# A change to a kernel

A Trainium2 kernel in raw Bass. Each change is traced through the code before it is run; then its result is given, and at the end why.

## The inputs

From the reference program:

~~~python
kernel_name = 'mk_sandwich_d1_jaxref_r8_4e29d8'
~~~

The reference program's inputs, by name, type and shape:

~~~text
L0_attn_x: float32 [16, 512, 128]
L0_attn_ln_w: float32 [4, 128]
L0_attn_ln_b: float32 [4, 128]
L0_attn_log_dt: float32 [4, 128]
L0_attn_A_re_log: float32 [4, 128, 32]
L0_attn_A_im: float32 [4, 128, 32]
L0_attn_C_re: float32 [4, 128, 32]
L0_attn_C_im: float32 [4, 128, 32]
L0_attn_D_skip: float32 [4, 128]
L0_attn_W_out: float32 [4, 256, 128]
L0_attn_b_out: float32 [4, 256]
L0_ffn_w1: float32 [8, 512, 128]
L0_ffn_w2: float32 [8, 128, 256]
L0_ffn_router_w: float32 [8, 128]
~~~

## The kernel

This version passes the check below. Parts that the changes do not touch are left out, as marked.

~~~python
import concourse.bass as bass
from concourse import mybir
from contextlib import ExitStack
P = 128
NL, H, N = 4, 128, 32
B, L = 16, 512
J = L // P
TILES = J * B
CHUNK = 16
CHUNKS = TILES // CHUNK
PART = 8
NORMS = TILES // PART
QUADS = TILES // 4
# ... lines 14 to 17 left out
UNITS = [range(q, q + 2) for q in range(0, QUADS - 2, 2)] + [range(QUADS - 2, QUADS - 1), range(QUADS - 1, QUADS)]
E, I = 8, 256
# ... lines 20 to 25 left out
XTS = [2 * P * tiles // XP + E for tiles in SEG_TILES]
FIRSTS = [sum(XTS[:g]) for g in range(SEGS)]
EXPERT_TILES = sum(XTS)
MOST_X = max(XTS)
UNROLL = 8
RING = 8
NA, NB = 16, 32
GROUP = 4
GROUPS = H // GROUP
SLOTS = 12
TOEP_SLOTS = SLOTS + 3
WORK_SLOTS = 8
SUM_GROUP, TURN_GROUP, BIAS_LAG = 5, 9, 11
KPAD = 128
KROW = KPAD + L
# ... lines 41 to 49 left out
TWO_PI = 6.283185307179586
TWO_PI_HI = 6.28125
TWO_PI_LO = TWO_PI - TWO_PI_HI
Z_SCALE = 1024.0
K_SCALE = 8192.0
W_SCALE = 256.0
# ... lines 56 to 61 stand in the diff
        self.eng, self.sem, self.base, self.n = eng, sem, base, 0
    def done(self, ins):
        ins.then_inc(self.sem, 1)
        self.n += 1
    def after(self):
        self.eng.wait_ge(self.sem, self.base + self.n)
def n_at(n):
    return n if isinstance(n, int) else EXPERT_TILES // 2
def tile_steps(eng, step):
    def straight(n, new_turn=False):
        step(n, n % RING, lambda o, d: (n + o) // d, new_turn)
    turns = (EXPERT_TILES - 1 - 6) // UNROLL
# ... lines 74 to 80 left out
def build(nc, x, a_re_log, a_im, c_re, c_im, log_dt, d_skip, ln_w, ln_b, w_out, b_rows, w1, w2, router, out):
    kd = nc.dram_tensor("kernels_dram", [NL, H, KROW, 2], F16)
# ... lines 83 to 85 left out
    with ctx:
        def sb(name, shape):
            return ctx.enter_context(nc.sbuf_tensor(name, shape, F32))
        def sem(name):
            return ctx.enter_context(nc.semaphore(name))
        psum = ctx.enter_context(nc.psum_tensor("bank", [P, 8, 512], F32))
        bank = [psum[:, i, :] for i in range(8)]
        hres = sb("hres", [P, TILES, H])
# ... lines 94 to 100 left out
        toep_flat = toep[:, 0:WORK_SLOTS].rearrange("p s g l -> p (s g l)")
# ... lines 102 to 112 left out
        mean_of, rstd_of, shift_of = (sb(name, [P, CHUNKS, CHUNK]) for name in ("mean_of", "rstd_of", "shift_of"))
# ... lines 114 to 116 left out
        ident = sb("ident", [P, P])
        wo_cur = sb("wo_cur", [P, 2 * H])
        w_cur = sb("w_cur", [P, H])
# ... lines 120 to 130 left out
        half_pi = sb("half_pi", [P, 1])
        def shift_part(p):
            return shift_of[:, p // 2, p % 2 * PART:(p % 2 + 1) * PART]
        def mean_part(p):
            return mean_of[:, p // 2, p % 2 * PART:(p % 2 + 1) * PART]
        def rstd_part(p):
            return rstd_of[:, p // 2, p % 2 * PART:(p % 2 + 1) * PART]
        def var_part(p):
            return var[:, p % 2 * PART:(p % 2 + 1) * PART]
        def gate_of(q):
            return psum[:, q % 2 * 2:q % 2 * 2 + 2, :].rearrange("p b (t n) -> p (b t) n", t=2)[:, :, H:2 * H]
        def value_of(q):
            return psum[:, q % 2 * 2:q % 2 * 2 + 2, :].rearrange("p b (t n) -> p (b t) n", t=2)[:, :, 0:H]
        def tiles_of(buf, quads):
            return buf[:, :, :].rearrange("p c t -> p (c t)")[:, quads[0] * 4:(quads[-1] + 1) * 4]
        par = ln_tmp[:, 4:12, :]
# ... lines 147 to 153 stand in the diff
        q_im = big(zbuf, H * NB, NB)
        ybuf_flat = toep[:, WORK_SLOTS:SLOTS].rearrange("p s g l -> p (s g l)")
# ... lines 156 to 169 stand in the diff
                     for half in (ln_tmp, sm) for at in range(0, CHUNK, 4)]
        unit_bufs = [ln_tmp[:, at:at + 4, :] for at in range(0, CHUNK, 4)]
        k_row = ln_tmp[:, 0:4, :].rearrange("p a h -> p (a h)")
        k_pair = k_row.bitcast(F16).rearrange("p (l k) -> p l k", k=2)
        k_sum = ln_tmp[:, 4:8, :].rearrange("p a h -> p (a h)")
        y_bias = ln_tmp[:, :, :].rearrange("p a h -> p (a h)").rearrange("p (j h t) -> p j h t", j=J, t=4)
        wo = sm[:, 12:14, :].rearrange("p a h -> p (a h)")
        b_rest = [sm[0:3, 2 * k:2 * k + 2, :].rearrange("p a h -> p (a h)") for k in range(3)]
        b_piece = sm[0:3, 6:9, :].rearrange("p a h -> p (a h)").bitcast(BF16).rearrange("p (k n) -> p k n", k=3)
        router_sb = sb("router_sb", [P, E])
# ... lines 180 to 210 left out
        n_tiles, ends, base = (part(E) for _ in range(3))
# ... lines 212 to 226 left out
        s_const, s_iota, s_sel = sem("const_ready"), sem("iota_ready"), sem("sel_ready")
        s_dve, s_lay_dve = sem("dve_steps"), sem("layer_dve_steps")
        s_act, s_wo = sem("act_steps"), sem("wo_ready")
        s_w_in, s_wo_in = sem("norm_weight_loaded"), sem("out_weights_loaded")
        s_k_row, s_k_sum, s_yb_ps, s_yb = (sem("k_row_loaded"), sem("k_sum_ready"),
                                                     sem("y_bias_psum"), sem("y_bias_ready"))
# ... lines 233 to 241 stand in the diff
        s_blk0 = sem("blk_zeroed")
        s_same0, s_same, s_bound_in, s_bound, s_pw, s_pwT, s_unscale = (
            sem("same_layer_zeroed"), sem("same_layer_ready"), sem("bound_terms"), sem("bound_psum"),
            sem("unscale_rows"), sem("unscale_psum"), sem("unscale_ready"))
# ... lines 246 to 252 stand in the diff
        s_yT, s_gelu, s_w, s_glu_in = sem("yT_done"), sem("gelu_done"), sem("w_done"), sem("glu_in")
        s_glu, s_hadd = sem("glu_done"), sem("h_added")
        s_x2, s_z2, s_z2T, s_z2sb = sem("x_reloaded"), sem("z2_ready"), sem("z2T_psum"), sem("z2T_ready")
        s_x1, s_bn2, s_z2_in, s_lead, s_lexp, s_weight = (sem("x1_ready"), sem("z2_stats_done"), sem("z2_norm_in"),
                                                         sem("logits_less_top"), sem("logits_exp"), sem("token_weights"))
# ... lines 258 to 261 left out
        s_scat = [sem(f"scattered{c}") for c in range(CHUNKS)]
        s_gath = [sem(f"gathered{p}") for p in range(NORMS)]
# ... lines 264 to 270 left out
        s_h_in, s_h = sem("first_norm_in"), sem("h_ready")
        s_res, s_out = sem("result_ready"), sem("out_stored")
        glu16 = glu_work.rearrange("p a b n -> p (a b n)").bitcast(F16).rearrange("p (s g l k) -> p s g l k", s=2, g=GROUP, k=2)
        def toep_slot(g):
            s = g % TOEP_SLOTS
            if s < SLOTS:
                return toep16[:, s]
            return glu16[:, s - SLOTS] if s < SLOTS + 2 else toep_last[:, :, :].bitcast(F16).rearrange("p g (l k) -> p g l k", k=2)
        block = ctx.enter_context(nc.Block())
        @block.sync
        def _(sp):
            sp.dma_start(par[:, 0, :], a_re_log).then_inc(s_par, 16)
            for layer in range(NL):
                sp.dma_start(par[layer * N:(layer + 1) * N, 1, :],
                             bass.AP(log_dt.tensor, layer * H, [[0, N], [1, H]])).then_inc(s_par, 16)
# ... lines 286 to 288 left out
            for k, row_of in ((7, d_skip),):
                for layer in range(NL):
                    sp.dma_start(par[layer * N:(layer + 1) * N, k, :],
                                 bass.AP(row_of.tensor, layer * H, [[0, N], [1, H]])).then_inc(s_scale, 16)
            sp.dma_start(hres[:, :, :], x).then_inc(s_x, 16)
            sp.dma_start(lnb[:, :], ln_b).then_inc(s_wts, 16)
            sp.dma_start(w_cur[:, :], bass.AP(ln_w.tensor, 0, [[0, P], [1, H]])).then_inc(s_w_in, 16)
            sp.dma_start(router_sb[:, :], router).then_inc(s_wts, 16)
            sp.wait_ge(s_const, 1)
            sp.dma_start(kd[:, :, 0:KPAD, :].rearrange("l h k i -> h l (k i)"),
                         zeros.bitcast(F16)).then_inc(s_kz, 16)
            for g in range(SEGS):
# ... lines 301 to 333 stand in the diff
            sp.wait_ge(s_bu, NL)
            sp.wait_ge(s_wo, 2 * NL)
            sp.dma_start(stage[0], w1[:, 0:E // 2, :]).then_inc(s_ew[0], 16)
            last_in_ybuf = max(g for g in range(GROUPS) if WORK_SLOTS <= g % TOEP_SLOTS < SLOTS)
            sp.wait_ge(s_conv, GROUPS + (NL - 1) * GROUPS + last_in_ybuf + 1)
            sp.dma_start(ybuf[:, :, :], x).then_inc(s_x2, 16)
            sp.wait_ge(s_conv, GROUPS + NL * GROUPS)
# ... lines 341 to 359 left out
            for g in range(SEGS):
                first, xt = FIRSTS[g], XTS[g]
# ... lines 362 to 380 left out
            for p in range(NORMS):
                tiles = slice(p * PART, (p + 1) * PART)
                sp.wait_ge(s_res, p + 1)
                sp.dma_start(out[:, tiles, :], hres[:, tiles, :]).then_inc(s_out, 16)
            sp.wait_ge(s_out, 16 * NORMS)
        @block.gpsimd
        def _(pool):
# ... lines 388 to 399 stand in the diff
                rows = slice(layer * N, (layer + 1) * N)
                nc.gpsimd.memset(same_layer[rows, rows], 1.0).then_inc(s_same, 1)
            pool.wait_ge(s_same, NL)
            pool.wait_ge(s_sel, 3)
            nc.gpsimd.affine_select(out=ident[:, :], in_=ident[:, :], compare_op=ALU.not_equal, fill=1.0,
# ... lines 405 to 428 stand in the diff
            def moments_of(steps, quads, stats, sums, diff, m2, s_in):
                n = len(quads) * 4
                first = quads[0] % 4 * 4
                at = slice(first, first + n)
                mean_u, rstd_u, shift_u = (tiles_of(buf, quads) for buf in (mean_of, rstd_of, shift_of))
                steps.done(G.tensor_tensor(sums[:, at, :], stats[:, at, 1:3], stats[:, at, 4:6], ALU.add))
                steps.done(G.tensor_tensor(diff[:, at], stats[:, at, 1], stats[:, at, 4], ALU.subtract))
                steps.after()
                steps.done(G.tensor_tensor(diff[:, at], diff[:, at], diff[:, at], ALU.mult))
                steps.done(G.tensor_scalar(m2[:, at], sums[:, at, 1], 4.0 / H, 4.0 * EPS, ALU.mult, ALU.add))
# ... lines 439 to 445 left out
            def weigh(layer):
                pool.wait_ge(s_w_in, (layer + 1) * 16)
                for g in range(GROUPS - 2):
                    pool.wait_ge(s_y, 4 + layer * GROUPS + g + 1)
# ... lines 450 to 460 left out
            pool.wait_ge(s_conv, GROUPS + NL * GROUPS)
            nc.gpsimd.iota(rank, pattern=[[-1, E]], base=E, channel_multiplier=0,
                           allow_small_or_imprecise_dtypes=True).then_inc(s_mc, 1)
            nc.gpsimd.iota(tile_no, pattern=[[1, MOST_X]], base=0, channel_multiplier=0,
                           allow_small_or_imprecise_dtypes=True).then_inc(s_mc, 1)
# ... lines 466 to 468 left out
            nc.gpsimd.affine_select(out=below, in_=all_ones, compare_op=ALU.is_gt, fill=0.0,
                                    base=0, pattern=[[1, P]], channel_multiplier=-1).then_inc(s_mc, 1)
# ... lines 471 to 493 left out
            def gather(p, k, at=0, n=PART, last_tile=None):
# ... lines 495 to 498 left out
                for t in range(p * PART + at, p * PART + at + n):
                    if last_tile is not None:
                        after_a_tile(last_tile)
                    nc.gpsimd.indirect_dma_start(
                        out=y_of(k, t)[:, 0, :], out_offset=None, in_=y_sorted[g][:, :],
                        in_offset=bass.IndirectOffsetOnAxis(ap=slot[:, k, t:t + 1], axis=0)).then_inc(s_gath[p], 16)
# ... lines 505 to 524 left out
            for p in range(NORMS - 2, NORMS):
                for k in range(2):
                    for at_t in range(0, PART, 4):
                        gather(p, k, at_t, 4)
                        if r < NORMS - 2:
                            last_root(r)
                            r += 1
            for r in range(NORMS - 2, NORMS):
                last_root(r)
        @block.scalar
        def _(act):
            A = nc.scalar.activation
            act.wait_ge(s_par, 16 * (4 + NL))
            A(sm[:, 0, :], par[:, 1, :], ACT.Exp).then_inc(s_exp1, 1)
# ... lines 539 to 581 stand in the diff
            act.wait_ge(s_unscale, 1)
            def normalize(q, base, unit, by_dve):
                act.wait_ge(s_norm_in, unit)
                if q >= len(norm_bufs):
                    act.wait_ge(s_z, base * QUADS + q - len(norm_bufs) + 1)
                rstd_q, shift_q = tiles_of(rstd_of, [q]), tiles_of(shift_of, [q])
                for k in range(4 - by_dve):
                    A(norm_bufs[q % len(norm_bufs)][:, :, k], hres[:, q * 4 + k, :], ACT.Identity,
                      scale=rstd_q[:, k:k + 1], bias=shift_q[:, k:k + 1]).then_inc(s_norm, 1)
            def high_part(q, base, norms, norms_dve, scale=2.0 * Z_SCALE):
                act.wait_ge(s_norm, norms)
                act.wait_ge(s_norm_dve, norms_dve)
                A(z_conv[:, q, :, :, 0], norm_bufs[q % len(norm_bufs)], ACT.Copy, scale=scale).then_inc(s_z1, 1)
# ... lines 595 to 600 left out
            def in_conv(layer):
                A(b_cur[:, :], lnb[:, bass.ds(layer, 1)], ACT.Copy, scale=Z_SCALE).then_inc(s_cur, 1)
                A(unscale_cur[:, :], unscale[:, bass.ds(layer, 1)], ACT.Copy).then_inc(s_cur, 1)
                act.wait_ge(s_yb_ps, layer + 1)
                A(y_bias.rearrange("p j h t -> p (j h) t"), bank[4].unsqueeze(2).to_broadcast([P, J * H, 4]), ACT.Copy).then_inc(s_yb, 1)
                act.wait_ge(s_wo_in, (layer + 1) * 16)
                for half, scale in ((0, 0.5), (1, 1.0)):
                    cols = slice(half * H, (half + 1) * H)
                    A(wo_cur[:, cols], wo[:, cols], ACT.Copy, scale=scale).then_inc(s_wo, 1)
                act.wait_ge(s_cur, (layer + 1) * 2)
            def glu_parts(layer):
                def gelu(q):
# ... lines 613 to 615 left out
                    A(g_act[:, q % 2, :, :], back, ACT.Gelu_apprx_tanh, scale=unscale_cur[:, 0:1]).then_inc(s_gelu, 1)
                def tanh(q):
                    act.wait_ge(s_w, layer * QUADS + q + 1)
                    act.wait_ge(s_glu, layer * QUADS + q + 1)
                    A(g_tanh[:, q % 2], gate_of(q), ACT.Tanh, scale=0.5).then_inc(s_glu_in, 1)
                return gelu, tanh
            with act.Fori(0, NL - 1) as layer:
# ... lines 623 to 625 left out
                def normalize_q(q):
                    unit = [q in quads for quads in UNITS].index(True)
# ... lines 628 to 646 left out
            def high_weights(i):
                act.wait_ge(s_ew[i], 16)
                if i == 0:
                    act.wait_ge(s_conv, GROUPS + NL * GROUPS)
                A(pair_of[i][:, 0], stage[i], ACT.Copy, scale=W_SCALE).then_inc(s_whi, 1)
            def normalize_h(q):
                act.wait_ge(s_norm_in, CHUNKS + (NL - 1) * len(UNITS) + q // 2 + 1)
# ... lines 654 to 656 left out
                for k in range(4):
                    A(unit_bufs[q % len(unit_bufs)][:, k, :], hres[:, q * 4 + k, :], ACT.Identity,
                      scale=rstd_q[:, k:k + 1], bias=shift_q[:, k:k + 1]).then_inc(s_norm, 1)
            def normalize_z2(q):
                act.wait_ge(s_z2_in, q // 2 + 1)
                rstd_q, shift_q = tiles_of(rstd_of, [q]), tiles_of(shift_of, [q])
                for k in range(4):
                    A(ybuf[:, q * 4 + k, :], hres[:, q * 4 + k, :], ACT.Identity,
                      scale=rstd_q[:, k:k + 1], bias=shift_q[:, k:k + 1]).then_inc(s_z2, 1)
            def z2T_copy(q):
                act.wait_ge(s_z2T, q + 1)
                A(z2T[:, q % 2, :], bank[4], ACT.Copy).then_inc(s_z2sb, 1)
# ... lines 669 to 682 left out
            A(logits, logits, ACT.Exp, scale=2.0).then_inc(s_lexp, 1)
            A(top[:, 1, :], top[:, 1, :], ACT.Exp, scale=2.0).then_inc(s_lexp, 1)
            def xT_high(n, k):
# ... lines 686 to 688 left out
                A(xT[:, k % 2, 0:XP], bank[k % 2][:, 0:XP], ACT.Copy, scale=2.0 * Z_SCALE).then_inc(s_xThi, 1)
            def step(n, k, div):
                if n_at(n) < EXPERT_TILES - 1:
                    xT_high(n + 1, k + 1)
                if n_at(n) < EXPERT_TILES:
                    act.wait_ge(s_hid, n + 1)
                    A(gate_act[:, k % 2, :], bank[2 + k % 2 * 2][:, :], ACT.Silu,
                      scale=1.0 / (Z_SCALE * W_SCALE)).then_inc(s_silu, 1)
                if n_at(n) >= 2:
# ... lines 698 to 702 left out
                    A(y_tile[:, m, :], bank[6 + m % 2][:, 0:2 * H], ACT.Copy,
                      scale=1.0 / (I_SCALE * W_SCALE)).then_inc(s_yout, 1)
                if n_at(n) < EXPERT_TILES:
                    act.wait_ge(s_inner, n + 1)
                    A(inner16[:, k % 4, 0, :], inner[:, k % 2, :], ACT.Copy,
                      scale=I_SCALE / (Z_SCALE * W_SCALE)).then_inc(s_ihi, 1)
            xT_high(0, 0)
            tile_steps(act, lambda n, k, div, _: step(n, k, div))
            for p in range(NORMS + 2):
                if p < NORMS:
                    if p == 0:
                        act.wait_ge(s_weight, 2)
                    act.wait_ge(s_gath[p], 16 * 2 * PART)
                    for t in range(PART):
                        y1 = y_of(0, p * PART, PART)[:, t, :]
                        A(y1, y1, ACT.Copy, scale=weight[:, 0, p * PART + t:p * PART + t + 1]).then_inc(s_w1y, 1)
                if p > 1:
                    act.wait_ge(s_last_in, p - 1)
                    for t in range(PART):
                        y1 = y_of(0, (p - 2) * PART, PART)[:, t, :]
                        A(y1, y1, ACT.Identity, scale=rstd_part(p - 2)[:, t:t + 1],
                          bias=shift_part(p - 2)[:, t:t + 1]).then_inc(s_last, 1)
        @block.tensor
        def _(pe):
            MM = nc.tensor.matmul
            pe.wait_ge(s_same, NL)
# ... lines 729 to 736 stand in the diff
            with pe.Fori(0, 4) as g2:
                for s in range(2):
                    pe.wait_ge(s_blk, (g2 * 2 + s + 1) * 2 * NL)
                    pe.wait_ge(s_ksb, g2 * 2 + s + 1)
                    MM(bank[s][0:NL * NA, :], d_sel[:, :, :].rearrange("p l a -> p (l a)"),
                       d_row[:, bass.ds((g2 * 2 + s) * 16, 16), :], start=True, stop=False)
                    for c in range(16):
                        for k, q in ((0, q_re), (1, q_im)):
                            last = MM(bank[s][0:NL * NA, c * NB:(c + 1) * NB],
                                      cp_blk[:, s, k, c, :, :].rearrange("p l a -> p (l a)"),
                                      q[:, bass.ds((g2 * 2 + s) * 16 + c, 1), :].rearrange("p a b -> p (a b)"),
                                      start=False, stop=(c == 15 and k == 1))
                    last.then_inc(s_kps, 1)
            pe.wait_ge(s_ones, 1)
            pe.sem_inc(s_conv, GROUPS)
            pe.wait_ge(s_wts, 16 * 2)
            def convolve(layer):
                pe.wait_ge(s_z, (layer + 1) * QUADS)
                for g in range(GROUPS):
                    users = len(range(g % TOEP_SLOTS, GROUPS, TOEP_SLOTS))
                    pe.wait_ge(s_toep[g % TOEP_SLOTS], (layer * users + g // TOEP_SLOTS + 1) * 16)
                    pe.wait_ge(s_y, layer * GROUPS + g + 1)
# ... lines 759 to 765 left out
                    last.then_inc(s_conv, 1)
# ... lines 767 to 771 left out
                pe.wait_ge(s_yfull, (layer + 1) * GROUPS)
# ... lines 773 to 861 left out
            def step(n, k, div, new_turn):
# ... lines 863 to 878 left out
                if n_at(n) >= 2:
# ... lines 880 to 886 left out
                    for t in range(2):
                        for piece in range(I // P):
                            for i, (px, pw) in enumerate(PARTS):
                                at_tok = piece * XP + t * P
                                last = MM(bank[6 + m % 2][:, t * H:(t + 1) * H], inner16[:, m % 4, px, at_tok:at_tok + P],
                                          w2_row[:, bass.ds(e + (pw * 2 + piece) * H, H)],
# ... lines 893 to 896 left out
        @block.vector
        def _(dve):
            V = nc.vector
            TT, STT, TS = V.tensor_tensor, V.scalar_tensor_tensor, V.tensor_scalar
# ... lines 901 to 918 stand in the diff
                if tiles is not None:
                    for k in range(CHUNK):
                        sp.done(V.bn_stats(stats[:, k, :], tiles(k)))
                sp.after()
                sp.done(TT(mean, stats[:, at, 1], stats[:, at, 4], ALU.add))
                sp.done(TT(diff[:, at], stats[:, at, 1], stats[:, at, 4], ALU.subtract))
                sp.done(TT(m2[:, at], stats[:, at, 2], stats[:, at, 5], ALU.add))
                sp.after()
                sp.done(TS(mean, mean, 0.5, None, ALU.mult))
                sp.done(STT(diff[:, at], diff[:, at], 0.25 / scale ** 2, diff[:, at], ALU.mult, ALU.mult))
                sp.done(TS(m2[:, at], m2[:, at], 1.0 / H / scale ** 2, EPS / scale ** 2, ALU.mult, ALU.add))
                sp.after()
                if roots is not None:
                    dve.wait_ge(s_rstd, roots)
                TT(var[:, at], m2[:, at], diff[:, at], ALU.add).then_inc(s_var, 1)
            def first_moments(i):
                which, c = FIRST_NORMS[i]
                if which == "h":
                    dve.wait_ge(s_h, (c + 1) * CHUNK)
                moments(st, lambda k: hres[:, c * CHUNK + k, :], mean_of[:, c], i if i > 0 else None,
                        scale=Z_SCALE if which == "h" else 1.0)
            def first_shift(c):
                dve.wait_ge(s_rstd, c + 1)
                STT(shift_of[:, c], mean_of[:, c], -1.0, rstd_of[:, c], ALU.mult, ALU.mult).then_inc(s_h_in, 1)
            st.done(V.memset(d_row, 0.0))
            dve.wait_ge(s_exp1, 2)
# ... lines 945 to 961 stand in the diff
            dve.wait_ge(s_e2, 3)
            st.done(TS(sm[:, 10, :], t, -1.0, 1.0, ALU.mult, ALU.add))
            st.after()
            st.done(V.reciprocal(sm[:, 10, :], sm[:, 10, :]))
            st.after()
            st.done(STT(sm[:, 11, :], t, 2.0, sm[:, 10, :], ALU.mult, ALU.mult))
            st.done(STT(sm[:, 14, :], sin_h, -2.0, sin_h, ALU.mult, ALU.mult))
# ... lines 969 to 1007 left out
            TT(sm[:, 0, :], sm[:, 14, :], sm[:, 15, :], ALU.add).then_inc(s_bound_in, 1)
# ... lines 1009 to 1011 left out
            st.done(TS(sm[:, 10, :], sm[:, 10, :], 1e-30, None, ALU.max))
# ... lines 1013 to 1015 left out
            TS(sm[:, 0, :], sm[:, 10, :], 1.0 / (K_SCALE * Z_SCALE), None, ALU.mult).then_inc(s_pw, 1)
            st.done(V.reciprocal(sm[:, 14, :], sm[:, 10, :]))
            st.after()
            st.done(STT(sm[:, 11, :], sm[:, 14, :], K_SCALE, sm[:, 11, :], ALU.mult, ALU.mult))
            st.done(STT(sm[:, 13, :], sm[:, 14, :], K_SCALE, sm[:, 13, :], ALU.mult, ALU.mult))
# ... lines 1021 to 1039 stand in the diff
                rstd_q, shift_q = tiles_of(rstd_of, [q]), tiles_of(shift_of, [q])
                for k in range(4 - by_dve, 4):
                    TS(norm_bufs[q % len(norm_bufs)][:, :, k], hres[:, q * 4 + k, :], rstd_q[:, k:k + 1],
                       shift_q[:, k:k + 1], ALU.mult, ALU.add).then_inc(s_norm_dve, 1)
            def low_part(q, i, scale=2.0 * Z_SCALE):
                dve.wait_ge(s_z1, i + 1)
                hi, lo = (z_conv[:, q, :, :, k] for k in range(2))
# ... lines 1047 to 1082 stand in the diff
                if q > 1:
                    low_part(q - 2, q - 2, 1.0)
            LAYER_STEPS = 12
            dve.sem_inc(s_y, 4)
            def in_conv(layer):
                sp = Steps(dve, s_lay_dve, layer * LAYER_STEPS)
                def reduce(g):
                    dve.wait_ge(s_conv, GROUPS + layer * GROUPS + g + 1)
                    V.tensor_reduce(y_conv[:, :, g].rearrange("p q c t -> p c q t"),
                                    bank[g % 4][:, :].rearrange("p (c q t k) -> p c q t k", c=GROUP, t=4, k=2),
                                    AX.X, ALU.add).then_inc(s_y, 1)
                def bias(g):
                    if g >= GROUPS - 2:
                        dve.wait_ge(s_w_in, (layer + 1) * 16)
                        dve.wait_ge(s_y, 4 + layer * GROUPS + g + 1)
# ... lines 1098 to 1101 left out
                    else:
                        dve.wait_ge(s_yw, layer * (GROUPS - 2) + g + 1)
# ... lines 1104 to 1106 left out
                    TT(y, y, b, ALU.add).then_inc(s_yfull, 1)
                def kernel_sum():
                    dve.wait_ge(s_k_row, (layer + 1) * 16)
# ... lines 1110 to 1114 left out
                    TS(k_sum, k_sum, b_cur[:, 0:1], None, ALU.mult).then_inc(s_k_sum, 1)
                def bias_rows():
                    dve.wait_ge(s_brow, (layer + 1) * 16)
# ... lines 1118 to 1129 left out
                    STT(bu_cur[:, :], b_piece[:, 2], ident[0:3, 2:3], b_rest[2], ALU.mult, ALU.add).then_inc(s_bu, 1)
# ... lines 1131 to 1148 left out
            def glu_parts(layer):
                def glu(q):
                    dve.wait_ge(s_glu_in, layer * QUADS + q + 1)
                    STT(g_out[:, q % 2], g_tanh[:, q % 2], 1.0, value_of(q), ALU.add, ALU.mult).then_inc(s_glu, 1)
                def residual(q):
                    dve.wait_ge(s_glu, 2 + layer * QUADS + q + 1)
                    h4 = hres[:, q * 4:(q + 1) * 4, :]
                    TT(h4, g_out[:, q % 2], h4, ALU.add).then_inc(s_hadd, 1)
                    dve.wait_ge(s_hadd, layer * QUADS + q + 1)
                    if q >= 4:
                        dve.wait_ge(s_norm_in, CHUNKS + layer * len(UNITS) + unit_of(q - 4) + 1)
                    for k in range(4):
                        V.bn_stats(stats[:, q % 4 * 4 + k, :], hres[:, q * 4 + k, :]).then_inc(s_bn, 1)
                return glu, residual
            with dve.Fori(0, NL - 1) as layer:
                in_conv(layer)
                glu, residual = glu_parts(layer)
                def normalize_q(q):
                    dve.wait_ge(s_norm_in, CHUNKS + layer * len(UNITS) + unit_of(q) + 1)
# ... lines 1168 to 1190 left out
            def add_x(q):
# ... lines 1192 to 1195 left out
                STT(hres[:, tiles, :], unit_bufs[q % len(unit_bufs)], 2.0, ybuf[:, tiles, :], ALU.mult, ALU.add).then_inc(s_x1, 1)
# ... lines 1197 to 1199 left out
                for k in range(4):
                    V.bn_stats(z2_stats[:, q % 4 * 4 + k, :], hres[:, q * 4 + k, :]).then_inc(s_bn2, 1)
            def low_weights(i):
                dve.wait_ge(s_whi, i + 1)
                STT(pair_of[i][:, 1], stage[i], W_SCALE, pair_of[i][:, 0], ALU.mult, ALU.subtract).then_inc(s_wlo, 1)
            def choose(c):
# ... lines 1206 to 1211 left out
                V.tensor_copy(logits[:, tiles, :], bank[5][:, 0:CHUNK * E].rearrange("p (t e) -> p t e", e=E)).then_inc(s_lread, 1)
# ... lines 1213 to 1232 left out
                TT(mask[:, 0:CHUNK], hot_of[:, 0, 0:CHUNK], hot_of[:, 1, 0:CHUNK], ALU.add).then_inc(s_mask, 1)
            def leads():
                TT(logits, logits, top[:, 0, :].unsqueeze(2).to_broadcast([P, TILES, E]), ALU.subtract).then_inc(s_lead, 1)
                TT(top[:, 1, :], top[:, 1, :], top[:, 0, :], ALU.subtract).then_inc(s_lead, 1)
            def token_weights():
# ... lines 1238 to 1240 left out
                V.reciprocal(weight[:, 0, :], total).then_inc(s_weight, 1)
# ... lines 1242 to 1357 left out
~~~

## The check

Each version is built for the chip and then run in the instruction-level simulator with its race detector on. The run must end, and the outputs must be finite and agree with the reference within bounds. A version can fail by a data race, a semaphore race, a deadlock, NaN or inf, wrong values, a read of memory that it has not written, or a refusal by the build. The simulator fills memory that was never written with NaN and refuses most reads of bytes that still belong to an earlier tile.

## Change 1, to the kernel above

~~~diff
--- before.py
+++ after.py
@@ -56,6 +56,7 @@
 I_SCALE = 16.0
 ROUND = 12582912.0
 PI = 3.1415925
+TURN = 6.283185
 FIRST_NORMS = [(which, c) for which in "xh" for c in range(TILES // CHUNK)]
 class Steps:
     def __init__(self, eng, sem, base=0):
@@ -147,7 +148,7 @@
         sm = sb("sm", [P, 16, H])
         d_row = glu_work[:].rearrange("p a b n -> p (a b n)").rearrange("p (h b) -> p h b", h=H)
         d_sel = sb("d_sel", [P, NL, NA])
-        iota = sb("iota", [P, NB + NA])
+        iota = sb("iota", [P, NB])
         def big(buf, at, n):
             return buf[:, at:at + H * n].rearrange("p (h n) -> p h n", h=H)
         q_re = big(zbuf, 0, NB)
@@ -156,14 +157,12 @@
         cp_re = big(ybuf_flat, 0, NA)
         cp_im = big(ybuf_flat, H * NA, NA)
         q_ang = big(ybuf_flat, 2 * H * NA, NB)
-        q_cnt = big(toep_flat, 6 * H * NA, NB)
+        q_mag = big(toep_flat, 6 * H * NA, NB)
         p_ang = big(toep_flat, 0, NA)
         p_cnt = big(toep_flat, H * NA, NA)
         p_mag = big(toep_flat, 2 * H * NA, NA)
         p_sin = big(toep_flat, 3 * H * NA, NA)
-        p_t1 = big(toep_flat, 4 * H * NA, NA)
-        p_t2 = big(toep_flat, 5 * H * NA, NA)
-        cp_blk = toep_flat[:, 6 * H * NA:8 * H * NA].rearrange("p (s k c l a) -> p s k c l a", s=2, k=2, c=16, l=NL)
+        cp_blk = toep_flat[:, 4 * H * NA:6 * H * NA].rearrange("p (s k c l a) -> p s k c l a", s=2, k=2, c=16, l=NL)
         k_sb = q_ang[0:NL * NA].bitcast(F16).rearrange("p h (b k) -> p h b k", k=2)
         zeros = ln_tmp[:, 0:4, :]
         norm_bufs = [half[:, at:at + 4, :].rearrange("p t h -> p (t h)").rearrange("p (h t) -> p h t", t=4)
@@ -233,9 +232,9 @@
         s_brow, s_bu, s_cur = sem("b_row_loaded"), sem("bu_ready"), sem("layer_columns_ready")
         s_yw, s_yfull = sem("y_weighted"), sem("y_biased")
         s_bn, s_moment = sem("bn_stats_done"), sem("moment_steps")
-        s_exp1, s_small, s_pmag, s_pcyc = sem("exp_small"), sem("small_ready"), sem("p_mag_in"), sem("p_cycles")
+        s_exp1, s_small, s_pcyc = sem("exp_small"), sem("small_ready"), sem("p_cycles")
         s_e2 = sem("act_small_done")
-        s_qmag_in, s_pmag_done, s_qmag_done = sem("q_mag_in"), sem("p_mag_done"), sem("q_mag_done")
+        s_pmag_done, s_qmag_done = sem("p_mag_done"), sem("q_mag_done")
         s_qcyc, s_ptrig, s_qtrig = sem("q_cycles"), sem("p_trig"), sem("q_trig")
         s_cp, s_qready, s_dpad = sem("cp_ready"), sem("q_ready"), sem("dpad_ready")
         s_blk, s_kps, s_ksb = sem("blk_staged"), sem("kernel_psum"), sem("kernel_evacuated")
@@ -246,7 +245,7 @@
         s_norm_in, s_norm, s_norm_dve, s_z1 = (sem("norm_in"), sem("normalized"), sem("normalized_by_dve"), sem("z_high"))
         s_ones = sem("ones_ready")
         s_k1 = sem("kernel_high")
-        s_kd, s_kz = sem("kernels_stored"), sem("pad_stored")
+        s_kd0, s_kd, s_kz = sem("first_kernels_stored"), sem("kernels_stored"), sem("pad_stored")
         s_var, s_rstd = sem("ln_var"), sem("ln_rstd")
         s_toep = [sem(f"toep_loaded{s}") for s in range(TOEP_SLOTS)]
         s_z, s_conv, s_y = sem("z_ready"), sem("conv_done"), sem("y_ready")
@@ -301,33 +300,43 @@
                 sp.dma_start(z_sorted[g][:, :].rearrange("(p n k) h -> p n (k h)", p=P, k=4),
                              ln_tmp[:, 0:4, :].rearrange("p a h -> p (a h)").unsqueeze(1)
                              .to_broadcast([P, XTS[g] * XP // P // 4, 4 * H])).then_inc(s_fill, 16)
-            sp.wait_ge(s_ksb, 2 + H // 16)
-            for layer in range(NL):
-                sp.dma_start(kd[layer, :, KPAD:KROW, :].rearrange("h (a b) k -> a h (b k)", b=NB),
-                             k_sb[layer * NA:(layer + 1) * NA].rearrange("p h b k -> p h (b k)")).then_inc(s_kd, 16)
-            sp.wait_ge(s_kd, 16 * NL)
-            sp.wait_ge(s_kz, 16)
-            def load_kernels(layer):
-                for g in range(GROUPS):
-                    s = g % TOEP_SLOTS
-                    if g == TOEP_SLOTS:
-                        sp.wait_ge(s_z, (layer + 1) * QUADS)
-                        sp.dma_start(k_row, bass.AP(kd, layer * (H * KROW * 2) + KPAD * 2, [[KROW * 2, P], [1, 2 * L]])
-                                     .bitcast(F32)).then_inc(s_k_row, 16)
-                        sp.dma_start(wo, bass.AP(w_out.tensor, layer * (2 * H), [[NL * 2 * H, P], [1, 2 * H]])).then_inc(s_wo_in, 16)
-                        sp.dma_start(b_rest[0], bass.AP(b_rows.tensor, layer * (2 * H), [[0, 3], [1, 2 * H]])).then_inc(s_brow, 16)
-                    last_user = g - TOEP_SLOTS if g >= TOEP_SLOTS else max(range(s, GROUPS, TOEP_SLOTS)) - GROUPS
-                    if SLOTS <= g < SLOTS + 2 and not (isinstance(layer, int) and layer == 0):
-                        sp.wait_ge(s_hadd, layer * QUADS)
-                        if g == SLOTS:
-                            sp.dma_start(w_cur[:, :], bass.AP(ln_w.tensor, layer * H, [[0, P], [1, H]])).then_inc(s_w_in, 16)
-                    else:
-                        sp.wait_ge(s_conv, layer * GROUPS + (GROUPS + last_user + 1))
-                    first = KPAD - (P - 1)
-                    src = bass.AP(kd, layer * (H * KROW * 2) + (g * GROUP * KROW + first) * 2,
-                                  [[2, P], [KROW * 2, GROUP], [1, 2 * L]])
-                    sp.dma_start(toep_slot(g).rearrange("p g l k -> p g (l k)"), src).then_inc(s_toep[s], 16)
-            load_kernels(0)
+            def load_group(layer, g):
+                s = g % TOEP_SLOTS
+                if g == TOEP_SLOTS:
+                    sp.wait_ge(s_z, (layer + 1) * QUADS)
+                    sp.dma_start(k_row, bass.AP(kd, layer * (H * KROW * 2) + KPAD * 2, [[KROW * 2, P], [1, 2 * L]])
+                                 .bitcast(F32)).then_inc(s_k_row, 16)
+                    sp.dma_start(wo, bass.AP(w_out.tensor, layer * (2 * H), [[NL * 2 * H, P], [1, 2 * H]])).then_inc(s_wo_in, 16)
+                    sp.dma_start(b_rest[0], bass.AP(b_rows.tensor, layer * (2 * H), [[0, 3], [1, 2 * H]])).then_inc(s_brow, 16)
+                last_user = g - TOEP_SLOTS if g >= TOEP_SLOTS else max(range(s, GROUPS, TOEP_SLOTS)) - GROUPS
+                if SLOTS <= g < SLOTS + 2 and not (isinstance(layer, int) and layer == 0):
+                    sp.wait_ge(s_hadd, layer * QUADS)
+                    if g == SLOTS:
+                        sp.dma_start(w_cur[:, :], bass.AP(ln_w.tensor, layer * H, [[0, P], [1, H]])).then_inc(s_w_in, 16)
+                else:
+                    sp.wait_ge(s_conv, layer * GROUPS + (GROUPS + last_user + 1))
+                first = KPAD - (P - 1)
+                src = bass.AP(kd, layer * (H * KROW * 2) + (g * GROUP * KROW + first) * 2,
+                              [[2, P], [KROW * 2, GROUP], [1, 2 * L]])
+                sp.dma_start(toep_slot(g).rearrange("p g l k -> p g (l k)"), src).then_inc(s_toep[s], 16)
+            def load_kernels(layer, first=0):
+                for g in range(first, GROUPS):
+                    load_group(layer, g)
+            KERNEL_GROUPS = H // 16
+            EARLY = 4
+            for kg in range(KERNEL_GROUPS):
+                sp.wait_ge(s_ksb, 2 + kg + 1)
+                for layer in range(NL):
+                    sp.dma_start(kd[layer, kg * 16:(kg + 1) * 16, KPAD:KROW, :].rearrange("h (a b) k -> a h (b k)", b=NB),
+                                 k_sb[layer * NA:(layer + 1) * NA, kg * 16:(kg + 1) * 16].rearrange("p h b k -> p h (b k)")
+                                 ).then_inc(s_kd0 if kg == 0 else s_kd, 16)
+                if kg == 1:
+                    sp.wait_ge(s_kz, 16)
+                    sp.wait_ge(s_kd0, 16 * NL)
+                    for g in range(EARLY):
+                        load_group(0, g)
+            sp.wait_ge(s_kd, 16 * NL * (KERNEL_GROUPS - 1))
+            load_kernels(0, EARLY)
             with sp.Fori(1, NL - 1) as layer:
                 load_kernels(layer)
             load_kernels(NL - 1)
@@ -388,12 +397,11 @@
             nc.gpsimd.memset(ln_tmp[:, 0:4, :], 0.0).then_inc(s_const, 1)
             nc.gpsimd.iota(iota[:, 0:NB], pattern=[[1, NB]], base=0, channel_multiplier=0,
                            allow_small_or_imprecise_dtypes=True).then_inc(s_iota, 1)
-            nc.gpsimd.iota(iota[:, NB:NB + NA], pattern=[[NB, NA]], base=0, channel_multiplier=0,
-                           allow_small_or_imprecise_dtypes=True).then_inc(s_iota, 1)
             nc.gpsimd.memset(ident[:, :], 0.0).then_inc(s_sel, 1)
             nc.gpsimd.memset(d_sel[:, :, :], 0.0).then_inc(s_sel, 1)
             nc.gpsimd.memset(neg_half[:, :], -0.5).then_inc(s_sel, 1)
             nc.gpsimd.memset(half_pi[:, :], TWO_PI / 4).then_inc(s_iota, 1)
+            nc.gpsimd.memset(cp_blk, 0.0).then_inc(s_blk0, 1)
             nc.gpsimd.memset(same_layer, 0.0).then_inc(s_same0, 1)
             pool.wait_ge(s_same0, 1)
             for layer in range(NL):
@@ -405,24 +413,10 @@
                                     base=0, pattern=[[-1, P]], channel_multiplier=1).then_inc(s_sel, 1)
             nc.gpsimd.affine_select(out=d_sel[:, :, 0:1], in_=d_sel[:, :, 0:1], compare_op=ALU.not_equal, fill=1.0,
                                     base=0, pattern=[[-N, NL], [0, 1]], channel_multiplier=1).then_inc(s_sel, 1)
-            pool.wait_ge(s_small, 1)
-            pool.wait_ge(s_iota, 2)
-            nc.gpsimd.tensor_tensor(p_mag, sm[:, 1, :].unsqueeze(2).to_broadcast([P, H, NA]),
-                                    iota[:, NB:NB + NA].unsqueeze(1).to_broadcast([P, H, NA]), ALU.mult).then_inc(s_pmag, 1)
-            nc.gpsimd.tensor_tensor(q_re, sm[:, 1, :].unsqueeze(2).to_broadcast([P, H, NB]),
-                                    iota[:, 0:NB].unsqueeze(1).to_broadcast([P, H, NB]), ALU.mult).then_inc(s_qmag_in, 1)
             def root(i, rstd=rstd[:, :], var=var[:, :]):
                 pool.wait_ge(s_var, i + 1)
                 nc.gpsimd.tensor_tensor(rstd, var, neg_half[:, 0:var.shape[1]], ALU.pow).then_inc(s_rstd, 1)
-            for i in range(2):
-                root(i, rstd_of[:, FIRST_NORMS[i][1]])
-            pool.wait_ge(s_qmag_done, 1)
-            pool.wait_ge(s_qtrig, 2)
-            nc.gpsimd.tensor_tensor(q_re, q_re, q_cnt, ALU.mult).then_inc(s_qready, 1)
-            nc.gpsimd.tensor_tensor(q_im, q_im, q_cnt, ALU.mult).then_inc(s_qready, 1)
-            pool.wait_ge(s_qready, 2)
-            nc.gpsimd.memset(cp_blk, 0.0).then_inc(s_blk0, 1)
-            for i in range(2, 2 * CHUNKS):
+            for i in range(2 * CHUNKS):
                 root(i, rstd_of[:, FIRST_NORMS[i][1]])
             G = nc.gpsimd
             MOMENT_STEPS = 7 * len(UNITS)
@@ -539,43 +533,59 @@
             A(sm[:, 2, :], par[:, 0, :], ACT.Exp).then_inc(s_exp1, 1)
             act.wait_ge(s_small, 1)
             A(sm[:, 3, :], sm[:, 1, :], ACT.Tanh, scale=0.5).then_inc(s_exp1, 1)
-            act.wait_ge(s_pmag, 1)
-            A(p_mag, p_mag, ACT.Exp).then_inc(s_pmag_done, 1)
-            act.wait_ge(s_qmag_in, 1)
-            act.wait_ge(s_qcyc, 1)
-            A(q_cnt, q_re, ACT.Exp).then_inc(s_qmag_done, 1)
-            act.wait_ge(s_iota, 3)
-            act.wait_ge(s_pcyc, 2)
+            for a in range(NA):
+                A(p_mag[:, :, a], sm[:, 1, :], ACT.Exp, scale=float(NB * a)).then_inc(s_pmag_done, 1)
+            for b in range(NB):
+                A(q_mag[:, :, b], sm[:, 1, :], ACT.Exp, scale=float(b)).then_inc(s_qmag_done, 1)
+            act.wait_ge(s_iota, 2)
+            act.wait_ge(s_pcyc, 1)
             A(sm[:, 5, :], sm[:, 4, :], ACT.Sin).then_inc(s_e2, 1)
             A(sm[:, 6, :], sm[:, 4, :], ACT.Sin, scale=0.5).then_inc(s_e2, 1)
             A(sm[:, 7, :], sm[:, 4, :], ACT.Abs).then_inc(s_act, 1)
-            A(p_sin, p_ang, ACT.Sin).then_inc(s_ptrig, 1)
+            act.wait_ge(s_pcyc, 2)
+            A(p_sin, p_ang, ACT.Sin, scale=-TURN).then_inc(s_ptrig, 1)
+            act.wait_ge(s_act, 1)
+            A(sm[:, 8, :], sm[:, 7, :], ACT.Sin, bias=half_pi[:, 0:1], scale=-1.0).then_inc(s_e2, 1)
             act.wait_ge(s_ptrig, 1)
             A(p_ang, p_ang, ACT.Abs).then_inc(s_act, 1)
             act.wait_ge(s_act, 2)
-            A(sm[:, 8, :], sm[:, 7, :], ACT.Sin, bias=half_pi[:, 0:1], scale=-1.0).then_inc(s_e2, 1)
-            A(p_cnt, p_ang, ACT.Sin, bias=half_pi[:, 0:1], scale=-1.0).then_inc(s_ptrig, 1)
-            act.wait_ge(s_qcyc, 2)
-            A(q_im, q_ang, ACT.Sin, scale=-1.0).then_inc(s_qtrig, 1)
+            A(p_cnt, p_ang, ACT.Sin, bias=half_pi[:, 0:1], scale=-TURN).then_inc(s_ptrig, 1)
+            act.wait_ge(s_qcyc, 1)
+            A(q_im, q_ang, ACT.Sin, scale=TURN).then_inc(s_qtrig, 1)
             act.wait_ge(s_qtrig, 1)
             A(q_ang, q_ang, ACT.Abs).then_inc(s_act, 1)
             act.wait_ge(s_act, 3)
-            act.wait_ge(s_qmag_done, 1)
-            A(q_re, q_ang, ACT.Sin, bias=half_pi[:, 0:1], scale=-1.0).then_inc(s_qtrig, 1)
-            act.wait_ge(s_cp, 1)
-            act.wait_ge(s_blk0, 1)
-            for g in range(H // 16):
+            A(q_re, q_ang, ACT.Sin, bias=half_pi[:, 0:1], scale=-TURN).then_inc(s_qtrig, 1)
+            def block(g):
                 act.wait_ge(s_kps, g + 1)
                 for layer in range(NL):
                     rows = slice(layer * N, (layer + 1) * N)
                     for k, src in ((0, cp_re), (1, cp_im)):
                         A(cp_blk[rows, g % 2, k, :, layer, :], src[rows, g * 16:(g + 1) * 16, :],
                           ACT.Copy).then_inc(s_blk, 1)
-                act.wait_ge(s_h_in, g // 2 + 1)
+            def first_normal(p):
+                act.wait_ge(s_h_in, p // 2 + 1)
                 for k in range(PART):
-                    tile = hres[:, g * PART + k, :]
-                    A(tile, tile, ACT.Identity, scale=rstd_part(g)[:, k:k + 1],
-                      bias=shift_part(g)[:, k:k + 1]).then_inc(s_h, 1)
+                    tile = hres[:, p * PART + k, :]
+                    A(tile, tile, ACT.Identity, scale=rstd_part(p)[:, k:k + 1],
+                      bias=shift_part(p)[:, k:k + 1]).then_inc(s_h, 1)
+            first_normal(0)
+            first_normal(1)
+            act.wait_ge(s_cp, 1)
+            act.wait_ge(s_blk0, 1)
+            for g in range(3):
+                block(g)
+            first_normal(2)
+            block(3)
+            block(4)
+            first_normal(3)
+            block(5)
+            block(6)
+            first_normal(4)
+            block(7)
+            for p in range(5, NORMS):
+                first_normal(p)
+            act.wait_ge(s_kps, 2 + H // 16)
             act.wait_ge(s_wts, 16 * 2)
             act.wait_ge(s_pwT, 1)
             A(unscale[:, :], bank[3][:, 0:P:N], ACT.Copy).then_inc(s_unscale, 1)
@@ -729,8 +739,8 @@
             pe.wait_ge(s_bound_in, 1)
             MM(bank[2][:, 0:H], same_layer, sm[:, 0, :], start=True, stop=True).then_inc(s_bound, 1)
             pe.wait_ge(s_pw, 1)
+            pe.wait_ge(s_sel, 5)
             nc.tensor.transpose(bank[3][:, 0:P], sm[:, 0, :], ident[:, :]).then_inc(s_pwT, 1)
-            pe.wait_ge(s_sel, 5)
             pe.sem_inc(s_kps, 2)
             pe.wait_ge(s_dpad, 1)
             pe.wait_ge(s_qready, 2)
@@ -901,18 +911,21 @@
             dve.sem_inc(s_ksb, 2)
             dve.sem_inc(s_glu, 2)
             st = Steps(dve, s_dve)
-            def turns(ang, cnt, after_count=None):
+            def turn_off(out, ang, cnt):
                 st.done(TS(cnt, ang, 1.0 / TWO_PI, ROUND, ALU.mult, ALU.add))
                 st.after()
                 st.done(TS(cnt, cnt, ROUND, None, ALU.subtract))
                 st.after()
-                st.done(STT(ang, cnt, -TWO_PI_HI, ang, ALU.mult, ALU.add))
-                st.after()
-                st.done(STT(ang, cnt, -TWO_PI_LO, ang, ALU.mult, ALU.add))
-                st.after()
-                if after_count is not None:
-                    dve.sem_inc(after_count, 1)
-                return TS(ang, ang, PI, -PI, ALU.min, ALU.max)
+                st.done(STT(out, cnt, -TWO_PI_HI, ang, ALU.mult, ALU.add))
+                st.after()
+                st.done(STT(out, cnt, -TWO_PI_LO, out, ALU.mult, ALU.add))
+                st.after()
+            def part_of_turn(ang, cnt, unit, n):
+                st.done(TT(ang, over(unit, n), iota[:, 0:n].unsqueeze(1).to_broadcast([P, H, n]), ALU.mult))
+                st.after()
+                st.done(TS(cnt, ang, ROUND, None, ALU.add))
+                st.after()
+                return STT(ang, cnt, ROUND, ang, ALU.subtract, ALU.subtract)
             def over(v, n):
                 return v.unsqueeze(2).to_broadcast([P, H, n])
             def moments(sp, tiles, mean=mean[:, :], roots=None, at=slice(0, CHUNK), scale=1.0):
@@ -945,17 +958,19 @@
             STT(sm[:, 1, :], sm[:, 2, :], -1.0, sm[:, 0, :], ALU.mult, ALU.mult).then_inc(s_small, 1)
             st.done(TT(sm[:, 9, :], par[:, 2, :], sm[:, 0, :], ALU.mult))
             st.after()
-            st.done(V.tensor_copy(sm[:, 4, :], sm[:, 9, :]))
-            dve.wait_ge(s_iota, 3)
-            st.done(TT(p_ang, over(sm[:, 9, :], NA), iota[:, NB:NB + NA].unsqueeze(1).to_broadcast([P, H, NA]), ALU.mult))
-            st.done(TT(q_ang, over(sm[:, 9, :], NB), iota[:, 0:NB].unsqueeze(1).to_broadcast([P, H, NB]), ALU.mult))
-            st.after()
-            turns(sm[:, 4, :], sm[:, 10, :]).then_inc(s_pcyc, 1)
-            turns(p_ang, p_cnt).then_inc(s_pcyc, 1)
-            turns(q_ang, q_cnt, s_qcyc).then_inc(s_qcyc, 1)
+            turn_off(sm[:, 11, :], sm[:, 9, :], sm[:, 10, :])
+            TS(sm[:, 4, :], sm[:, 11, :], PI, -PI, ALU.min, ALU.max).then_inc(s_pcyc, 1)
+            st.done(TS(sm[:, 14, :], sm[:, 11, :], 1.0 / TWO_PI, None, ALU.mult))
+            st.done(TS(sm[:, 12, :], sm[:, 11, :], float(NB), None, ALU.mult))
+            st.after()
+            turn_off(sm[:, 13, :], sm[:, 12, :], sm[:, 10, :])
+            st.done(TS(sm[:, 15, :], sm[:, 13, :], 1.0 / TWO_PI, None, ALU.mult))
+            st.after()
+            dve.wait_ge(s_iota, 2)
+            part_of_turn(p_ang, cp_re, sm[:, 15, :], NA).then_inc(s_pcyc, 1)
+            part_of_turn(q_ang, q_re, sm[:, 14, :], NB).then_inc(s_qcyc, 1)
             dve.wait_ge(s_x, 16)
             first_moments(0)
-            first_moments(1)
             t, sin_y, sin_h, cos_y, e_re, e_im = (sm[:, k, :] for k in (3, 5, 6, 8, 12, 13))
             aim = par[:, 2, :]
             dve.wait_ge(s_exp1, 3)
@@ -1021,19 +1036,25 @@
             STT(d_row[:, :, 0:1], sm[:, 14, :].unsqueeze(2), K_SCALE, par[:, 7, :].unsqueeze(2),
                 ALU.mult, ALU.mult).then_inc(s_dpad, 1)
             st.after()
-            dve.wait_ge(s_pmag_done, 1)
+            first_shift(0)
+            dve.wait_ge(s_pmag_done, NA)
             dve.wait_ge(s_ptrig, 2)
             st.done(TT(p_cnt, p_cnt, p_mag, ALU.mult))
             st.done(TT(p_sin, p_sin, p_mag, ALU.mult))
             st.after()
             c_r, c_i = over(sm[:, 11, :], NA), over(sm[:, 13, :], NA)
-            st.done(TT(p_t1, c_r, p_cnt, ALU.mult))
-            st.done(TT(p_t2, c_i, p_sin, ALU.mult))
-            st.done(TT(p_ang, c_r, p_sin, ALU.mult))
+            st.done(TT(cp_re, c_r, p_cnt, ALU.mult))
+            st.done(TT(p_ang, c_i, p_sin, ALU.mult))
+            st.done(TT(cp_im, c_r, p_sin, ALU.mult))
             st.done(TT(p_mag, c_i, p_cnt, ALU.mult))
             st.after()
-            st.done(TT(cp_re, p_t1, p_t2, ALU.subtract))
-            TT(cp_im, p_ang, p_mag, ALU.add).then_inc(s_cp, 1)
+            st.done(TT(cp_re, cp_re, p_ang, ALU.subtract))
+            TT(cp_im, cp_im, p_mag, ALU.add).then_inc(s_cp, 1)
+            st.after()
+            dve.wait_ge(s_qmag_done, NB)
+            dve.wait_ge(s_qtrig, 2)
+            TT(q_re, q_re, q_mag, ALU.mult).then_inc(s_qready, 1)
+            TT(q_im, q_im, q_mag, ALU.mult).then_inc(s_qready, 1)
             def normalize(q, by_dve, z_done):
                 if z_done is not None:
                     dve.wait_ge(s_z, z_done)
@@ -1047,36 +1068,46 @@
                 STT(lo, norm_bufs[q % len(norm_bufs)], scale, hi, ALU.mult, ALU.subtract).then_inc(s_z, 1)
             def row(buf, t):
                 return buf[:, bass.ds(t, 1), :].rearrange("p a h -> p (a h)")
-            dve.wait_ge(s_qtrig, 2)
-            first_shift(0)
-            first_shift(1)
-            for g in range(H // 16):
-                if g in (1, 2):
-                    first_shift(g + 1)
-                if g in (0, 1):
-                    first_moments(2 + g)
-                elif g % 2 == 0:
-                    first_moments(CHUNKS + g // 2 - 1)
+            def evacuate(g):
                 dve.wait_ge(s_kps, 2 + g + 1)
                 k_ps = bank[g % 2][0:NL * NA, :].rearrange("p (c b) -> p c b", b=NB)
                 part = [k_sb[:, g * 16:(g + 1) * 16, :, k] for k in range(2)]
                 V.tensor_copy(part[0], k_ps).then_inc(s_k1, 1)
                 dve.wait_ge(s_k1, g + 1)
                 TT(part[1], k_ps, part[0], ALU.subtract).then_inc(s_ksb, 1)
+            def z_shift(c):
+                dve.wait_ge(s_rstd, CHUNKS + c + 1)
+                STT(shift_of[:, c], mean_of[:, c], -1.0, rstd_of[:, c], ALU.mult, ALU.mult).then_inc(s_norm_in, 1)
+            first_moments(1)
+            evacuate(0)
+            first_shift(1)
+            first_moments(2)
+            evacuate(1)
+            first_shift(2)
+            first_moments(3)
+            evacuate(2)
+            evacuate(3)
+            first_shift(3)
+            first_moments(CHUNKS)
+            evacuate(4)
+            first_moments(CHUNKS + 1)
+            evacuate(5)
+            evacuate(6)
+            evacuate(7)
             V.memset(ones, 1.0).then_inc(s_ones, 1)
             V.memset(one[:, :], 1.0).then_inc(s_ones, 1)
             dve.wait_ge(s_ones, 2)
             dve.wait_ge(s_kz, 16)
             dve.wait_ge(s_fill, 16 * SEGS)
-            dve.wait_ge(s_rstd, 2 * CHUNKS - 1)
-            for c in range(CHUNKS - 1):
-                STT(shift_of[:, c], mean_of[:, c], -1.0, rstd_of[:, c], ALU.mult, ALU.mult).then_inc(s_norm_in, 1)
-            first_moments(2 * CHUNKS - 1)
-            dve.wait_ge(s_rstd, 2 * CHUNKS)
-            STT(shift_of[:, CHUNKS - 1], mean_of[:, CHUNKS - 1], -1.0, rstd_of[:, CHUNKS - 1],
-                ALU.mult, ALU.mult).then_inc(s_norm_in, 1)
+            first_moments(CHUNKS + 2)
+            z_shift(0)
+            z_shift(1)
+            first_moments(CHUNKS + 3)
+            z_shift(2)
             for q in range(QUADS + 2):
                 if q < QUADS:
+                    if q == QUADS - 4:
+                        z_shift(CHUNKS - 1)
                     if q % 4 == 0:
                         dve.wait_ge(s_norm_in, q // 4 + 1)
                     normalize(q, FIRST_DVE_TILES, q - len(norm_bufs) + 1 if q >= len(norm_bufs) else None)
~~~

### Trace

1. Hunks in order:
   - Adds `TURN`. Shrinks `iota` to `[P, NB]`.
   - Replaces `q_cnt` by `q_mag` at toep section 6. Drops `p_t1` and `p_t2`. Moves `cp_blk` to sections 4-5.
   - Drops `s_pmag` and `s_qmag_in`; adds `s_kd0`.
   - SP stores the kernels in eight pieces and loads groups 0-3 after piece 1.
   - Pool zeroes `cp_blk` early, loses its multiplies, and runs the roots in one loop.
   - ACT makes the magnitudes with 48 `Exp`, changes the trig scales, and splits its loop into `block` and `first_normal`.
   - PE waits `s_sel` before the transpose.
   - DVE gets new range reduction, the q products, and a new order of moments, shifts and evacuations.

2. Storage. One toep slot is GROUP*L = 2048 words and H*NA = 2048, so section n is slot n. `p_ang`, `p_cnt`, `p_mag` and `p_sin` take 0-3, `cp_blk` 4-5, `q_mag` 6-7. `cp_re` is slot 8, `cp_im` 9, `q_ang` 10-11. None of them overlap.

3. Early load: can it read kernel rows not yet stored? Group g reads rows 4g..4g+3, so g = 0..3 reads rows 0..15 of layer 0, which is piece 0. `sp.wait_ge(s_kd0, 16 * NL)` waits for the full count, 64, of a semaphore that only piece 0 raises. The columns run from 1 to 1+127+511 = 639, the pad included, and `s_kz` is waited first. Pieces 1-7 start at row 16. The Trainium skill warns that DMAs in flight sharing a semaphore can fill one another's partial count; here the only wait on `s_kd` is the total, 16*4*7 = 448, so partial counts cannot satisfy it.

4. Does the early load overwrite p buffers, or hang? Group 0 has last_user = 30-32 = -2, so it waits `s_conv` >= 31. The only raise at that stage is `pe.sem_inc(s_conv, GROUPS)`, after PE's kernel loop and `s_ones`. SP therefore stalls at kg = 1 until the kernels are computed. Evacuations do not wait for stores, and `s_ones` is raised before DVE waits `s_kz` and `s_fill`, whose DMAs SP issued earlier. The stall ends, and the p buffers are dead by then. Slots 10 and 11, holding `k_sb`, are loaded only after the wait on 448.

5. Range reduction. `part_of_turn` gives (cnt - ROUND) - ang = -frac. `p_sin` with scale -TURN is +sin, as before. `q_im` with +TURN is -sin, matching the old scale -1. The cosines use pi/2 - TURN*|frac|. With |frac| <= 0.5 the argument is at most 3.1415925, below pi. `sm[12]` is 32*`sm[11]`, so unit `sm[15]` times a, a = 0..15, replaces the old step of NB. Magnitudes are exp(32a*sm1) and exp(b*sm1), including a = 0 and b = 0 with scale 0, giving 1. The values agree with the old ones.

6. Scratch. `cp_re` serves as the count for p and `q_re` for q. ACT writes `q_re` only after `s_qcyc` 1, which the STT reading it raises. DVE rewrites `cp_re` later, behind its own `st.after()` waits. `p_ang` is reused as a product after `s_ptrig` 2, when ACT has finished reading it. `sm[10]`-`sm[15]` are written, and `st.after()` stands before every dependent read. `sm[8]` reads `sm[7]` after `s_act` 1; the p `Abs` is 2 and the q `Abs` 3.

7. Constants. `s_iota` now has two increments, the iota and `half_pi`; ACT and DVE wait 2. Removing Pool's multiplies removed waits on `s_small`, `s_qmag_done` and `s_qtrig`. Is `ident` then ready for PE's transpose? `pe.wait_ge(s_sel, 5)` now precedes it. `neg_half` is covered by Pool's own `s_sel` 3. `cp_blk` zero is ordered by ACT's `s_blk0` wait, then `s_blk` into PE.

8. q products now run on DVE after `s_qmag_done` 32 and `s_qtrig` 2, raising `s_qready` twice; PE waits 2. `k_sb` overwrites `q_ang` after that same `s_qtrig` wait. The q tables lie in `zbuf`, beneath z: does ACT overwrite them while PE reads? `act.wait_ge(s_kps, 2 + H // 16)` is 10, all eight groups.

9. Cross-wait run, with `s_kps` and `s_ksb` starting at 2.
   - ACT `first_normal(0)` and `(1)` need `s_h_in` 1, which DVE `first_shift(0)` gives before the p products. Pool's root 0 needs only `s_var` 1.
   - Blocks 0 and 1 pass; block 2 needs `s_kps` 3, PE group 0, which has `s_blk` 8 and `s_qready` 2.
   - DVE `evacuate(0)` needs 3, then `first_shift(1)` raises `s_h_in` 2 for `first_normal(2)` and `(3)`.
   - Block 4 needs 5: PE group 2, with `s_blk` 24 and `s_ksb` 3.
   - Block 5 needs 6: group 3, with block 3 and `evacuate(1)`.
   - DVE's `first_moments(4)` needs `s_h` 16, already given; `first_moments(5)` needs 32, given before block 5.
   - `first_normal(4)` needs `s_h_in` 3, given before `evacuate(2)`. Block 7 needs 8, group 5, with `evacuate(3)` done.
   - `evacuate(7)` needs 10, and `first_moments(6)` and `(7)` need 48 and 64, which `first_normal` 5-7 supply.
   
   No cycle appears.

10. Reused statistics. `rstd_of[:, c]`, `mean_of` and `shift_of` get h values over x values. The h moments first wait `s_h` (c+1)*16, so ACT has finished reading chunk c; root i follows `s_var` i+1. `var` is rewritten only after `s_rstd` i. `z_shift(c)` waits `s_rstd` 5+c.

11. `z_shift(3)` sits at q = 12, ahead of DVE's `s_norm_in` 4 wait. Could ACT wait for it while DVE waits ACT at q = 11? DVE there needs high part 9. ACT's loop driving first z is left out; only a lead of three quads would close a cycle, and no printed line shows one.

12. Weighed: no printed line gives a fault. The riskiest new access is the early load of kernels still being produced, closed by `s_kd0` at 64 with `s_kz`, and by `s_conv` for its destination. The z tail order depends partly on lines left out. The forecast is a pass.

Verdict before the run: it passes the check (chance of passing: 83 in 100).

### Result

The version passed the check. It also gave the right result on a Trainium2 chip.

## Why change 1 passed

A near version failed with a data race:

~~~text
RaceCondition: Single-core race (core 0)
READ(ident) without proper synchronization with prior op WRITE(ident) which is Pool instruction #18, but this READ is only synchronized with Pool instructions through #17.
Prior Instruction I-993 :  PL TensorScalarAffineSelect out=[dt.float32@ident_set:[[128, 128], [1, 128]]] in=[R[Pool_val_1065353216_994], dt.float32@ident_set:[[128, 128], [1, 128]]] base=0 pattern=[[-1, 128]] channel_multiplier=1 compare_op=AluOpType.not_equal fill_value=nan  update:S[sel_ready]++1
[cut]
~~~

From that version to this one:

~~~diff
--- before.py
+++ after.py
@@ -740,6 +740,6 @@
             MM(bank[2][:, 0:H], same_layer, sm[:, 0, :], start=True, stop=True).then_inc(s_bound, 1)
             pe.wait_ge(s_pw, 1)
+            pe.wait_ge(s_sel, 5)
             nc.tensor.transpose(bank[3][:, 0:P], sm[:, 0, :], ident[:, :]).then_inc(s_pwT, 1)
-            pe.wait_ge(s_sel, 5)
             pe.sem_inc(s_kps, 2)
             pe.wait_ge(s_dpad, 1)
~~~

The easiest place to break was PE's transpose of `sm[:, 0, :]` through `ident`, whose diagonal Pool fills by `affine_select`. `pe.wait_ge(s_sel, 5)`, now above it, closes this: `s_sel` gets exactly five increments (three memsets, the `ident` select, the `d_sel` select), so 5 means both selects are done.

The original kernel also had that wait below the transpose, but was protected indirectly. Before issuing `s_pw`, DVE ran `first_moments(1)`, with `dve.wait_ge(s_rstd, 1)` on a Pool root issued after the select. It also waited `s_e2` 3 from ACT, which had waited `s_pmag`, another Pool product after the select. The change removes the Pool products and moves `first_moments(1)` beyond the `s_pw` instruction, so neither path remains.

The near version kept the old wait place. Its message names READ(`ident`) against Pool #18, the `TensorScalarAffineSelect` that increments `sel_ready`, with the reader synchronized only through #17. #17 is likely the last `same_layer` memset, covered by `pe.wait_ge(s_same, NL)`. The deciding rule, shown by the message and the code: the reader needs a wait reaching that writer. The near version on a chip: not run.

The trace in hindsight. The forecast was right. Step 7 decided it: it asked whether `ident` was ready and closed it with `pe.wait_ge(s_sel, 5)`, which "now precedes" the transpose. It did not say which lost paths made that move necessary, namely `s_pmag` and `s_qmag_in` to `s_e2`, and the `s_rstd` wait in `first_moments(1)`; step 12 ranked the early kernel load above it.

The recounts hold: `s_conv` 31 for group 0, `s_kd` 448, last column 639, `s_ksb` 6 for PE group 5.

Step 11 rested on ACT's first z loop, which is left out; the pass settles that `z_shift(3)` at q = 12 forms no cycle.

To carry over. When a change removes or delays another engine's work, check for each cross-engine read whether it was ordered only through the waits that went with that work, and whether a direct wait counting the writer now precedes the read.
